# A change to a kernel

A Trainium2 kernel in Tile. Each change is traced through the code before it is run; then its result is given, and at the end why.

## The inputs

From the reference program:

~~~python
kernel_name = 'mk_metaformer_d2_conv_nhwc96_c05b38'
~~~

The reference program's inputs, by name, type and shape:

~~~text
x: float32 [8, 128, 128, 96]
L0_conv_w1: float32 [192, 96]
L0_conv_soa1_scale: float32 [1]
L0_conv_soa1_bias: float32 [1]
L0_conv_cw0: float32 [16, 9, 192, 2]
L0_conv_cw1: float32 [8, 4, 192, 2]
L0_conv_cw2: float32 [24, 13, 192, 2]
L0_conv_sp_w: float32 [48, 96]
L0_conv_bn_gamma: float32 [48]
L0_conv_bn_beta: float32 [48]
L0_conv_bn_mean: float32 [48]
L0_conv_bn_var: float32 [48]
L0_conv_fc1: float32 [36, 144]
L0_conv_mlp_scale: float32 [1]
L0_conv_mlp_bias: float32 [1]
L0_conv_fc2: float32 [576, 36]
L0_conv_w2: float32 [96, 192]
L0_ffn_W1: float32 [384, 96]
L0_ffn_b1: float32 [384]
L0_ffn_W2: float32 [96, 384]
L0_ffn_b2: float32 [96]
L1_conv_w1: float32 [192, 96]
L1_conv_soa1_scale: float32 [1]
L1_conv_soa1_bias: float32 [1]
L1_conv_cw0: float32 [16, 9, 192, 2]
L1_conv_cw1: float32 [8, 4, 192, 2]
L1_conv_cw2: float32 [24, 13, 192, 2]
L1_conv_sp_w: float32 [48, 96]
L1_conv_bn_gamma: float32 [48]
L1_conv_bn_beta: float32 [48]
L1_conv_bn_mean: float32 [48]
L1_conv_bn_var: float32 [48]
L1_conv_fc1: float32 [36, 144]
L1_conv_mlp_scale: float32 [1]
L1_conv_mlp_bias: float32 [1]
L1_conv_fc2: float32 [576, 36]
L1_conv_w2: float32 [96, 192]
L1_ffn_W1: float32 [384, 96]
L1_ffn_b1: float32 [384]
L1_ffn_W2: float32 [96, 384]
L1_ffn_b2: float32 [96]
~~~

## The kernel

This version passes the check below.

~~~python
from contextlib import ExitStack
import numpy as np
import concourse.bass as bass
import concourse.tile as tile
from concourse import mybir
from concourse._compat import with_exitstack
from concourse.masks import make_identity
F32 = mybir.dt.float32
F16 = mybir.dt.float16
F8 = mybir.dt.float8e5
AF = mybir.ActivationFunctionType
ALU = mybir.AluOpType
AX = mybir.AxisListType
PSUM = bass.MemoryType.PSUM
DRAM = bass.MemoryType.DRAM
B, H, W, C = 8, 128, 128, 96
M = 2 * C
NS = 3
SC = 48
RHID = 36
HID = 4 * C
NKW = W // 2 + 1
HH = H // 2
SCALES = ((16, 9), (8, 4), (24, 13))
NHS = sum(h for h, _ in SCALES)
NWS = sum(w for _, w in SCALES)
NG = 2 * NHS
GP = 112
RG = 8
RH = RG // 2
NRG = H // RG
KC = 4
NKC = NKW // KC
UM = 48
NA, NY = 3, 8
LAG = 2
WE = M + SC
SPECTRAL = (
    ("P", 0, 3), ("F", 0, 2), ("F", 6, -1), ("P", 3, 1), ("F", 2, 0), ("P", 4, 0), ("F", 1, 1),
    ("F", 3, 0), ("P", 5, 0), ("P", 1, 2), ("F", 4, 0), ("P", 6, 0), ("F", 5, 0), ("P", 2, 2),
    ("P", 7, 0),
)
SPATIAL = (
    ("S", 0, 3), ("S", 1, 2), ("S", 4, 0), ("S", 3, 1), ("S", 5, 0), ("S", 2, 2), ("S", 6, 0),
    ("S", 7, -1),
)
LAYER_INS = (
    "conv_w1", "conv_soa1_scale", "conv_soa1_bias", "cw", "conv_sp_w", "conv_bn_gamma",
    "conv_bn_beta", "conv_bn_mean", "conv_bn_var", "conv_fc1", "conv_mlp_scale",
    "conv_mlp_bias", "conv_fc2", "conv_w2", "ffn_W1", "ffn_b1", "ffn_W2", "ffn_b2",
)
def _cubic(t, a=-0.75):
    t = abs(t)
    if t <= 1.0:
        return (a + 2) * t**3 - (a + 3) * t**2 + 1.0
    if t < 2.0:
        return a * t**3 - 5 * a * t**2 + 8 * a * t - 4 * a
    return 0.0
def _resize_mat(old, new):
    m = np.zeros((new, old), np.float32)
    for j in range(new):
        s = j * (old - 1) / (new - 1)
        f = int(np.floor(s))
        for k in range(-1, 3):
            m[j, min(max(f + k, 0), old - 1)] += _cubic(s - (f + k))
    return m
def _constants():
    n = np.arange(128)
    ang = 2 * np.pi * ((n[:, None] * n[None, :]) % 128) / 128
    cos, sin = np.cos(ang), np.sin(ang)
    f = np.concatenate([cos[:, :65], -sin[:, 1:64]], 1) / 128
    fwd, inv = [], []
    for p in range(2):
        c, s = cos[:HH, p::2], sin[:HH, p::2]
        fwd.append(np.block([[c, -s], [s, c]]))
        inv.append(np.block([[c.T, s.T], [-s.T, c.T]]))
    d = np.concatenate([cos[:65], -sin[1:64]], 0) * 2 / 128
    d[0] /= 2
    d[64] /= 2
    rh = np.concatenate([_resize_mat(h, H) for h, _ in SCALES], 1).T
    rh = np.concatenate([rh[:, 0::2], rh[:, 1::2]], 1)
    rh2 = np.zeros((GP, 128))
    rh2[:NHS] = rh
    rh2[64:] = rh
    rw = np.concatenate([_resize_mat(w, NKW) for _, w in SCALES], 1).T
    mask = np.zeros((GP, NS))
    at = 0
    for s, (h, _) in enumerate(SCALES):
        for ri in range(2):
            mask[64 * ri + at : 64 * ri + at + h, s] = 1
        at += h
    made = dict(dft=f, fwd=np.stack(fwd, 1), inv=np.stack(inv, 1), idft=d, rh=rh2, rw=rw, mask=mask)
    return {k: np.ascontiguousarray(v, dtype=np.float32) for k, v in made.items()}
def _bc(ap, n):
    p, a = ap.shape
    return ap.unsqueeze(2).to_broadcast([p, a, n])
def _bc_mid(ap, n):
    p, a = ap.shape
    return ap.unsqueeze(1).to_broadcast([p, n, a])
@with_exitstack
def metaformer_kernel(ctx: ExitStack, tc: tile.TileContext, x, cst, layers, out):
    nc = tc.nc
    mm = nc.tensor.matmul
    dram = ctx.enter_context(tc.tile_pool(name="dram", bufs=1, space=DRAM))
    const = ctx.enter_context(tc.tile_pool(name="const", bufs=1))
    pp = ctx.enter_context(tc.tile_pool(name="psum", bufs=4, space=PSUM))
    def bank2(name):
        return pp.tile([128, 2, 512], F32, name=name, tag="d")
    ident = const.tile([128, 128], F32, name="ident")
    make_identity(nc, ident)
    kt = {}
    for k, v in cst.items():
        kt[k] = const.tile(list(v.shape), F32, name=f"k_{k}")
        nc.sync.dma_start(kt[k], v)
    ones = const.tile([128, 128], F32, name="ones")
    nc.vector.memset(ones, 1.0)
    mid = [dram.tile([W, H, C], F32, name=f"mid{b}") for b in range(B)]
    u_d = [dram.tile([NKW, GP, M], F32, name=f"u_d{l}") for l in range(len(layers))]
    a_d = [dram.tile([128, HH, 2, M], F32, name=f"a_d{i}") for i in range(NA)]
    y_d = [dram.tile([128, HH, 2, C], F32, name=f"y_d{i}") for i in range(NY)]
    def small_filters(us, l, p):
        pad = us.tile([NKW, GP - 2 * NHS, M], F32, name="pad", bufs=1)
        nc.gpsimd.memset(pad, 0.0)
        nc.sync.dma_start(u_d[l][:, NHS:64, :], pad)
        cws = []
        for m0 in range(0, M, UM):
            cw = us.tile([NWS, UM, NG], F32, name=f"cw{m0}", bufs=1)
            nc.sync.dma_start(cw, p["cw"][:, m0 : m0 + UM, :])
            cws.append(cw)
        for ri in range(2):
            u = us.tile([NKW, NHS, M], F32, name="u")
            for m0 in range(0, M, 16):
                ps = bank2("ps_u")[:NKW]
                for j in range(2):
                    m1 = (m0 + 8 * j) % UM
                    mm(
                        ps[:, j, : 8 * NHS].rearrange("p (m n) -> p m n", n=NHS),
                        kt["rw"],
                        cws[m0 // UM][:, m1 : m1 + 8, ri * NHS : (ri + 1) * NHS],
                        start=True,
                        stop=True,
                    )
                for j in range(2):
                    dst = u[:, :, m0 + 8 * j : m0 + 8 * j + 8].rearrange("p n m -> p m n")
                    o = ps[:, j, : 8 * NHS].rearrange("p (m n) -> p m n", n=NHS)
                    if j:
                        nc.vector.tensor_copy(dst, o)
                    else:
                        nc.scalar.copy(dst, o)
            nc.sync.dma_start(u_d[l][:, 64 * ri : 64 * ri + NHS, :], u)
    def prepare(us, l, p):
        wt = {}
        def load(name, shape, view, pool=us):
            t = pool.tile(shape, F32, name=f"{name}_{l}" if pool is const else name)
            nc.sync.dma_start(t, view)
            return t
        def kept(name, shape, dtype=F32):
            wt[name] = const.tile(shape, dtype, name=f"{name}_{l}")
            return wt[name]
        def row(v, n):
            return v.partition_broadcast(n)
        K1 = C + 1
        gam = load("gam", [K1, SC], row(p["conv_bn_gamma"], K1))
        bet = load("bet", [K1, SC], row(p["conv_bn_beta"], K1))
        bmu = load("bmu", [K1, SC], row(p["conv_bn_mean"], K1))
        bva = load("bva", [K1, SC], row(p["conv_bn_var"], K1))
        bns = us.tile([K1, SC], F32, name="bns")
        t0 = us.tile([K1, SC], F32, name="bn_t0")
        nc.vector.tensor_scalar(bva, bva, 1e-5, None, ALU.add)
        nc.scalar.activation(t0, bva, AF.Sqrt)
        nc.vector.reciprocal(bns, t0)
        nc.vector.tensor_tensor(t0, bns, bns, ALU.mult)
        nc.vector.tensor_tensor(t0, t0, bva, ALU.mult)
        nc.vector.tensor_scalar(t0, t0, -0.5, 1.5, ALU.mult, ALU.add)
        nc.vector.tensor_tensor(bns, bns, t0, ALU.mult)
        nc.vector.tensor_tensor(bns, bns, gam, ALU.mult)
        nc.vector.tensor_tensor(t0, bmu, bns, ALU.mult)
        raw = us.tile([C, WE], F32, name="raw")
        nc.sync.dma_start(raw[:, :M], p["conv_w1"])
        spw = load("spw", [C, SC], p["conv_sp_w"])
        nc.vector.tensor_tensor(raw[:, M:], spw, bns[:C], ALU.mult)
        fc1g = load("fc1g", [C, RHID], p["conv_fc1"][:C, :])
        fc1s = load("fc1s", [SC, RHID], p["conv_fc1"][C:, :])
        cen = us.tile([C, C], F32, name="cen")
        nc.vector.tensor_scalar(cen, ident[:C, :C], -1.0 / C, None, ALU.add)
        ps = bank2("ps_w")
        mm(ps[:C, 0, :WE], cen, raw, start=True, stop=True)
        mm(ps[:C, 1, :RHID], cen, fc1g, start=True, stop=True)
        w1 = kept("w1", [K1, WE])
        nc.scalar.copy(w1[:C], ps[:C, 0, :WE])
        nc.vector.memset(w1[C:], 0.0)
        nc.vector.tensor_tensor(w1[C:, M:], bet[C:], t0[C:], ALU.subtract)
        nc.scalar.mul(kept("fc1g", [C, RHID]), ps[:C, 1, :RHID], 1.0 / (H * W))
        nc.scalar.mul(kept("fc1s", [SC, RHID]), fc1s, 1.0 / (H * W))
        nc.sync.dma_start(kept("fc2", [RHID, NS * M]), p["conv_fc2"])
        nc.sync.dma_start(kept("mlp_s", [RHID, 1]), row(p["conv_mlp_scale"], RHID))
        nc.sync.dma_start(kept("mlp_b", [RHID, 1]), row(p["conv_mlp_bias"], RHID))
        soa_s = load("soa_s", [128, 1], row(p["conv_soa1_scale"], 128))
        nc.vector.tensor_scalar(kept("dft", [128, 128]), kt["dft"], soa_s, None, ALU.mult)
        dc = kept("dc", [HH, 1])
        nc.sync.dma_start(dc, row(p["conv_soa1_bias"], HH))
        nc.vector.tensor_scalar(dc, dc, 2.0, None, ALU.mult)
        nc.sync.dma_start(kept("w2a", [128, C]), p["conv_w2"][:128, :])
        w2b = kept("w2b", [128, 2 * C])
        nc.vector.memset(w2b, 0.0)
        for i in range(2):
            nc.sync.dma_start(w2b[64 * i : 64 * i + 64, i * C : (i + 1) * C], p["conv_w2"][128:, :])
        def quantised(name, shape, view):
            t = us.tile(shape, F32, name=f"{name}_f")
            nc.sync.dma_start(t, view)
            q = kept(f"{name}_q", shape, F8)
            nc.vector.tensor_copy(q, t, saturate=False)
            return q
        quantised("f1", [C, HID], p["ffn_W1"])
        quantised("f2", [128, HID // 128, C], p["ffn_W2"].rearrange("(k p) c -> p k c", p=128))
        b1q = quantised("b1", [128, HID // 128], p["ffn_b1"].rearrange("(k p) -> p k", p=128))
        b2q = quantised("b2", [128, C], p["ffn_b2"].partition_broadcast(128))
        nc.vector.tensor_copy(kept("b1", [128, HID // 128]), b1q)
        nc.vector.tensor_copy(kept("b2", [128, C], F16), b2q)
        return wt
    with tc.tile_pool(name="us", bufs=2) as us:
        wts = [prepare(us, l, p) for l, p in enumerate(layers)]
        for l, p in enumerate(layers):
            small_filters(us, l, p)
    xTs = [const.tile([C + 1, RG, 128], F32, name=f"xT{i}") for i in range(2)]
    for t in xTs:
        nc.vector.memset(t[C:], 1.0)
    ab = ctx.enter_context(tc.tile_pool(name="ab", bufs=2))
    def rows(ap, g):
        return ap.rearrange("w (s h) c -> w s h c", s=2)[:, :, g * RH : (g + 1) * RH, :]
    def row_stats(xt, eps, tag, want_mean):
        st = ab.tile([128, RG, 6], F32, name=f"st_{tag}")
        for j in range(RG):
            nc.vector.bn_stats(st[:, j, :], xt[:, j, :])
        me, qe, mo, qo = (st[:, :, i] for i in (1, 2, 4, 5))
        dm = ab.tile([128, RG], F32, name=f"dm_{tag}")
        nc.vector.tensor_tensor(dm, me, mo, ALU.subtract)
        mean = None
        if want_mean:
            mean = ab.tile([128, RG], F32, name=f"mean_{tag}")
            nc.vector.scalar_tensor_tensor(mean, dm, 0.5, mo, ALU.mult, ALU.add)
        nc.vector.scalar_tensor_tensor(dm, dm, 0.25, dm, ALU.mult, ALU.mult)
        var = ab.tile([128, RG], F32, name=f"var_{tag}")
        nc.vector.scalar_tensor_tensor(var, qe, C * eps, qo, ALU.add, ALU.add)
        nc.vector.scalar_tensor_tensor(var, var, 1.0 / C, dm, ALU.mult, ALU.add)
        std = ab.tile([128, RG], F32, name=f"std_{tag}")
        nc.scalar.activation(std, var, AF.Sqrt)
        return var, std, mean
    def inverse_std(var, std, tag):
        rs = ab.tile([128, RG], F32, name=f"rs_{tag}")
        nc.vector.reciprocal(rs, std)
        nc.vector.scalar_tensor_tensor(std, rs, -0.5, var, ALU.mult, ALU.mult)
        nc.vector.tensor_tensor(std, std, rs, ALU.mult)
        nc.vector.scalar_tensor_tensor(rs, std, 1.5, rs, ALU.add, ALU.mult)
        return rs
    class Job:
        def __init__(self, l, b):
            self.l, self.b, self.wt = l, b, wts[l]
            self.n = l * B + b
            self.src = x[b] if l == 0 else mid[b]
            self.dst = out[b] if l == len(layers) - 1 else mid[b]
            self.a, self.y = a_d[self.n % NA], y_d[self.n % NY]
    def pixels(jb, g):
        wt = jb.wt
        xt = ab.tile([128, 2, RH, C], F32, name="xt", bufs=3)
        nc.sync.dma_start(xt, rows(jb.src, g))
        yield
        if g == 0:
            jb.gs = ab.tile([C, NRG], F32, name="gs")
            jb.acc = ab.tile([128, 4, SC], F32, name="acc")
        xt = xt.rearrange("p s h c -> p (s h) c")
        var, std, _ = row_stats(xt, 1e-6, "a", False)
        yield
        rs = inverse_std(var, std, "a")
        xn = ab.tile([128, RG, C], F32, name="xn_a")
        nc.gpsimd.tensor_tensor(xn, xt, _bc(rs, C), ALU.mult)
        yield
        pt = bank2("pt_a").rearrange("p a (r t) -> p (a r) t", t=128)[:C]
        for j in range(RG):
            nc.tensor.transpose(pt[:, j, :], xn[:, j, :], ident)
        xT = xTs[g % 2]
        nc.scalar.activation(xT[:C], pt, AF.Copy, accum_out=jb.gs[:, g : g + 1])
        yield
        eos = []
        for i in range(0, RH, 2):
            pw = bank2("pw")[:, :, : 2 * WE]
            for s in range(2):
                for j in range(2):
                    o = pw[:, s, j * WE : (j + 1) * WE]
                    mm(o, xT[:, s * RH + i + j, :], wt["w1"], start=True, stop=True)
            r = ab.tile([128, 2, 2, WE], F32, name="r")
            nc.scalar.activation(r.rearrange("p s j c -> p s (j c)"), pw, AF.Relu)
            xs = ab.tile([128, 2, 2, M], F32, name="xs")
            pv = pw.rearrange("p s (j c) -> p s j c", c=WE)
            nc.vector.tensor_tensor(xs, pv[:, :, :, :M], r[:, :, :, :M], ALU.mult)
            rc = r[:, :, :, M:].rearrange("p s j c -> p (s j) c")
            eo = ab.tile([128, 2, 2, M], F32, name="eo")
            nc.gpsimd.tensor_tensor(eo[:, 0], xs[:, 0], xs[:, 1], ALU.add)
            nc.gpsimd.tensor_tensor(eo[:, 1], xs[:, 0], xs[:, 1], ALU.subtract)
            if g == 0 and i == 0:
                nc.gpsimd.tensor_copy(jb.acc, rc)
            else:
                nc.gpsimd.tensor_tensor(jb.acc, jb.acc, rc, ALU.add)
            eos.append(eo)
            yield
        at = ab.tile([128, RH, 2, M], F32, name="at")
        for i in range(0, RH, 2):
            pa = bank2("pa")[:, :, : 2 * M].rearrange("p e (j m) -> p e j m", m=M)
            for e in range(2):
                mm(pa[:, e], wt["dft"], eos[i // 2][:, e], start=True, stop=True)
            nc.scalar.copy(at[:, i : i + 2].rearrange("p j e m -> p e j m"), pa)
            if i + 2 < RH:
                yield
        nc.sync.dma_start(jb.a[:, g * RH : (g + 1) * RH], at)
        if g == NRG - 1:
            gate(jb)
        yield
    def gate(jb):
        wt = jb.wt
        gsum = ab.tile([C, 1], F32, name="gsum")
        nc.vector.tensor_reduce(gsum, jb.gs, AX.X, ALU.add)
        sacc = ab.tile([128, SC], F32, name="sacc")
        nc.vector.tensor_reduce(sacc, jb.acc.rearrange("p r s -> p s r"), AX.X, ALU.add)
        ps = bank2("ps_g")
        mm(ps[:SC, 0, 0:1], sacc, ones[:, 0:1], start=True, stop=True)
        ssum = ab.tile([SC, 1], F32, name="ssum")
        nc.vector.tensor_copy(ssum, ps[:SC, 0, 0:1])
        ph = ps[:RHID, 1, 0:1]
        mm(ph, wt["fc1g"], gsum, start=True, stop=False)
        mm(ph, wt["fc1s"], ssum, start=False, stop=True)
        hr = ab.tile([RHID, 1], F32, name="hr")
        hm = ab.tile([RHID, 1], F32, name="hm")
        nc.vector.tensor_scalar(hr, ph, 0.0, None, ALU.max)
        nc.vector.scalar_tensor_tensor(hm, hr, wt["mlp_s"], hr, ALU.mult, ALU.mult)
        nc.vector.tensor_tensor(hm, hm, wt["mlp_b"], ALU.add)
        hb = ab.tile([RHID, GP], F32, name="hb")
        nc.vector.tensor_scalar(hb, ones[:RHID, :GP], hm, None, ALU.mult)
        pl = bank2("pl")[:GP]
        mm(pl[:, 0, : 2 * M], hb, wt["fc2"][:, : 2 * M], start=True, stop=True)
        mm(pl[:, 1, :M], hb, wt["fc2"][:, 2 * M :], start=True, stop=True)
        lg = ab.tile([GP, NS, M], F32, name="lg", bufs=1)
        nc.scalar.copy(lg[:, :2, :], pl[:, 0, : 2 * M].rearrange("p (a b) -> p a b", b=M))
        nc.scalar.copy(lg[:, 2, :], pl[:, 1, :M])
        mx = ab.tile([GP, M], F32, name="mx", bufs=1)
        nc.vector.tensor_tensor(mx, lg[:, 0, :], lg[:, 1, :], ALU.max)
        nc.vector.tensor_tensor(mx, mx, lg[:, 2, :], ALU.max)
        nc.vector.tensor_tensor(lg, lg, _bc_mid(mx, NS), ALU.subtract)
        nc.scalar.activation(lg, lg, AF.Exp)
        den = mx
        nc.vector.tensor_tensor(den, lg[:, 0, :], lg[:, 1, :], ALU.add)
        nc.vector.tensor_tensor(den, den, lg[:, 2, :], ALU.add)
        nc.vector.reciprocal(den, den)
        rw = ab.tile([GP, M], F32, name="rw")
        nc.vector.tensor_scalar(rw, lg[:, 0, :], kt["mask"][:, 0:1], None, ALU.mult)
        for s in (1, 2):
            nc.vector.scalar_tensor_tensor(
                rw, lg[:, s, :], kt["mask"][:, s : s + 1], rw, ALU.mult, ALU.add
            )
        nc.vector.tensor_tensor(rw, rw, den, ALU.mult)
        jb.rw = rw
    def kws(k):
        return KC if k < NKC - 1 else KC + 1
    def frequencies(jb, k):
        wt = jb.wt
        n, k0 = kws(k), k * KC
        al = ab.tile([128, KC + 1, 2 * M], F32, name="al")
        ut = ab.tile([GP, KC + 1, M], F32, name="ut")
        av = jb.a.rearrange("k h e m -> h k (e m)")
        nc.sync.dma_start(al[:64, :n], av[:, k0 : k0 + n])
        lo, hi = (1 if k == 0 else 0), min(n, KC)
        if k == 0:
            nc.gpsimd.memset(al[64:, 0, :], 0.0)
        if n > KC:
            nc.gpsimd.memset(al[64:, KC, :], 0.0)
        nc.sync.dma_start(al[64:, lo:hi], av[:, 64 + k0 + lo : 64 + k0 + hi])
        nc.sync.dma_start(ut[:, :n], u_d[jb.l][k0 : k0 + n].rearrange("k n m -> n k m"))
        yield
        nc.gpsimd.tensor_tensor(ut[:, :n], ut[:, :n], _bc_mid(jb.rw, n), ALU.mult)
        if k == 0:
            nc.vector.tensor_scalar(al[:HH, 0, :M], al[:HH, 0, :M], wt["dc"], None, ALU.add)
        yield
        xfs = []
        for j in range(0, n, 2):
            u = min(2, n - j)
            sl = [(i, 0, j + i, 0, 128) for i in range(u)]
            sl += [(u, 64 * i, j + i, 128, 64) for i in range(u)]
            py = bank2("py").rearrange("p a (b e k) -> p (a b) e k", e=2, k=128)
            pf = bank2("pf")
            for e in range(2):
                for t, p0, jj, m0, nm in sl:
                    mm(
                        py[p0 : p0 + nm, t, e, :],
                        al[:, jj, e * M + m0 : e * M + m0 + nm],
                        kt["fwd"][:, e, :],
                        start=True,
                        stop=True,
                    )
            for t, p0, jj, m0, nm in sl:
                for i in range(2):
                    mm(
                        pf[p0 : p0 + nm, i, t * 128 : (t + 1) * 128],
                        ut[64 * i : 64 * i + NHS, jj, m0 : m0 + nm],
                        kt["rh"][64 * i : 64 * i + NHS, :],
                        start=True,
                        stop=True,
                    )
            cf = ab.tile([128, 2, 3, 128], F32, name="cf")
            pr = ab.tile([128, 2, 6, 2, HH], F32, name="pr")
            xf = ab.tile([128, 3, 2, 128], F32, name="xf", bufs=3)
            yv = py.rearrange("p t e (r k) -> p (t e) r k", k=HH)
            xv = xf.rearrange("p t e f -> p (t e) f")
            for t0, t1, q in ((0, 3, 128),) if u == 2 else ((0, 1, 128), (1, 2, 64)):
                cv = cf[:q, :, t0:t1, :].rearrange("p r t f -> p r (t f)")
                nc.scalar.copy(cv, pf[:q, :, t0 * 128 : t1 * 128])
                cr, ci = (cv[:, i, :].rearrange("p (t k) -> p t k", k=HH) for i in range(2))
                te = slice(2 * t0, 2 * t1)
                p0, p1, yq = pr[:q, 0, te], pr[:q, 1, te], yv[:q, te]
                crb = cr.unsqueeze(2).to_broadcast([q, 2 * (t1 - t0), 2, HH])
                nc.vector.tensor_tensor(p0, yq, crb, ALU.mult)
                nc.vector.scalar_tensor_tensor(
                    p1[:, :, 0, :], yq[:, :, 1, :], -1.0, ci, ALU.mult, ALU.mult
                )
                nc.vector.tensor_tensor(p1[:, :, 1, :], yq[:, :, 0, :], ci, ALU.mult)
                nc.gpsimd.tensor_tensor(
                    xv[:q, te],
                    p0.rearrange("p t r k -> p t (r k)"),
                    p1.rearrange("p t r k -> p t (r k)"),
                    ALU.add,
                )
            xfs.append((j, u, xf))
            if j + u != n - 1:
                yield
        zt = ab.tile([128, 2, (KC + 1) * C], F32, name="zt")
        for j, u, xf in xfs:
            pz = bank2("pz")
            for e in range(2):
                o = pz[:, e, :]
                kb = 64 * u
                mm(o[:, : u * C], xf[:kb, u, e, :], wt["w2b"][:kb, : u * C], start=True, stop=False)
                for t in range(u):
                    mm(
                        o[:, t * C : (t + 1) * C],
                        xf[:, t, e, :],
                        wt["w2a"],
                        start=False,
                        stop=t == u - 1,
                    )
            nc.scalar.copy(zt[:, :, j * C : (j + u) * C], pz[:, :, : u * C])
            if j + u != n - 1:
                yield
        pi = bank2("pi")
        for e in range(2):
            mm(pi[:, e, : n * C], kt["inv"][:, e, :], zt[:, e, : n * C], start=True, stop=True)
        yo = ab.tile([128, (KC + 1) * C], F32, name="yo")
        nc.scalar.copy(yo[:, : n * C], pi[:, 0, : n * C])
        yt = ab.tile([128, KC + 1, 2, C], F32, name="yt")
        for s, op in enumerate((ALU.add, ALU.subtract)):
            nc.vector.tensor_tensor(
                yt[:, :n, s, :],
                yo[:, : n * C].rearrange("p (k c) -> p k c", c=C),
                pi[:, 1, : n * C].rearrange("p (k c) -> p k c", c=C),
                op,
            )
        yv = jb.y.rearrange("k h s c -> h k (s c)")
        lo, hi = (1 if k == 0 else 0), min(n, KC)
        yi = yt.rearrange("p k s c -> p k (s c)")
        nc.sync.dma_start(yv[:, k0 : k0 + n], yi[:64, :n])
        nc.sync.dma_start(yv[:, 64 + k0 + lo : 64 + k0 + hi], yi[64:, lo:hi])
        yield
    def tokens(jb, g):
        wt = jb.wt
        v = ab.tile([128, RH, 2, C], F32, name="v", bufs=3)
        nc.sync.dma_start(v, jb.y[:, g * RH : (g + 1) * RH])
        xr = ab.tile([128, 2, RH, C], F32, name="xr", bufs=4)
        nc.sync.dma_start(xr, rows(jb.src, g))
        yield
        pr = bank2("ps_r")
        for s in range(2):
            mm(
                pr[:, s, : RH * C].rearrange("p (h c) -> p h c", c=C),
                kt["idft"],
                v[:, :, s, :],
                start=True,
                stop=True,
            )
        xv = xr.rearrange("p s h c -> p s (h c)")
        nc.vector.tensor_tensor(xv, pr[:, :, : RH * C], xv, ALU.add)
        x8 = xr.rearrange("p s h c -> p (s h) c")
        var, std, mean = row_stats(x8, 1e-5, "c", True)
        yield
        rs = inverse_std(var, std, "c")
        xn = ab.tile([128, RG, C], F32, name="xn_c")
        for j in range(RG):
            nc.vector.tensor_scalar(
                xn[:, j, :], x8[:, j, :], mean[:, j : j + 1], rs[:, j : j + 1],
                ALU.subtract, ALU.mult,
            )
        yield
        pt = bank2("pt_c")[:C]
        for j in range(RG):
            nc.tensor.transpose(pt[:, j // 4, (j % 4) * 128 : (j % 4 + 1) * 128], xn[:, j, :], ident)
        xq = ab.tile([C, 2, 512], F8, name="xq")
        nc.scalar.activation(xq, pt, AF.Copy, saturate=False)
        yield
        h8 = ab.tile([128, 3, 1024], F8, name="h8")
        for k in range(3):
            pm = bank2("pm")
            fk = wt["f1_q"][:, k * 128 : (k + 1) * 128]
            for s in range(2):
                mm(pm[:, s, :], fk, xq[:, s, :], start=True, stop=True)
            y16 = ab.tile([128, 2, 512], F16, name="y16", bufs=3)
            nc.scalar.copy(y16, pm)
            a16 = ab.tile([128, 2, 512], F16, name="a16", bufs=3)
            nc.vector.tensor_scalar(a16, y16, wt["b1"][:, k : k + 1], 0.0, ALU.add, ALU.max)
            nc.gpsimd.tensor_copy(
                h8[:, k, :].rearrange("p (a b) -> p a b", a=2), a16, saturate=False
            )
            yield
        po = bank2("po")
        for j in range(RG):
            for k in range(3):
                mm(
                    po[:, j // 4, (j % 4) * C : (j % 4 + 1) * C],
                    h8[:, k, j * 128 : (j + 1) * 128],
                    wt["f2_q"][:, k, :],
                    start=k == 0,
                    stop=k == 2,
                )
        o16 = ab.tile([128, RG, C], F16, name="o16")
        nc.scalar.copy(o16.rearrange("p (a b) c -> p a (b c)", a=2), po[:, :, : RH * C])
        nc.vector.tensor_tensor(o16, o16, _bc_mid(wt["b2"], RG), ALU.add)
        y = ab.tile([128, 2, RH, C], F32, name="y")
        nc.gpsimd.tensor_tensor(y.rearrange("p s h c -> p (s h) c"), x8, o16, ALU.add)
        nc.sync.dma_start(rows(jb.dst, g), y)
        yield
    stages = {"P": pixels, "F": frequencies, "S": tokens}
    def run(jobs, offset, table):
        at = {}
        n = NRG * len(jobs)
        for t in range(-3, n + max(offset.values()) + 3):
            for stage, step, ahead in table:
                i = t - offset[stage] + ahead
                if not 0 <= i < n:
                    continue
                if step == 0:
                    at[stage, i] = stages[stage](jobs[i // NRG], i % NRG)
                next(at[stage, i])
    for l in range(len(layers)):
        jobs = [Job(l, b) for b in range(B)]
        run(jobs, {"P": 0, "F": NRG + LAG}, SPECTRAL)
        run(jobs, {"S": 0}, SPATIAL)
def kernel(**inputs):
    import concourse.bacc as _bacc
    from concourse.bass_utils import run_bass_kernel_spmd as _run
    nc = _bacc.Bacc("TRN2", target_bir_lowering=False, num_devices=1)
    arrays = {}
    def give(name, a):
        a = np.ascontiguousarray(a)
        arrays[f"in_{name}_dram"] = a
        dt = mybir.dt.from_np(a.dtype)
        return nc.dram_tensor(f"in_{name}_dram", a.shape, dt, kind="ExternalInput").ap()
    x = give("x", np.asarray(inputs["x"]).transpose(0, 2, 1, 3))
    cst = {k: give(f"c_{k}", v) for k, v in _constants().items()}
    layers = []
    for l in range(2):
        p = {}
        for name in LAYER_INS:
            if name == "cw":
                cw = np.zeros((NWS, M, 2, NHS), np.float32)
                hs = ws = 0
                for s, (h, w) in enumerate(SCALES):
                    v = np.asarray(inputs[f"L{l}_conv_cw{s}"])
                    cw[ws : ws + w, :, :, hs : hs + h] = v.transpose(1, 2, 3, 0)
                    hs, ws = hs + h, ws + w
                a = cw.reshape(NWS, M, NG)
            else:
                a = np.asarray(inputs[f"L{l}_{name}"]).T
            p[name] = give(f"L{l}_{name}", a)
        layers.append(p)
    out = nc.dram_tensor("out_0_dram", (B, W, H, C), F32, kind="ExternalOutput").ap()
    with tile.TileContext(nc) as tc:
        metaformer_kernel(tc, x, cst, layers, out)
    r = _run(nc, [arrays], core_ids=[0])
    return np.ascontiguousarray(r.results[0]["out_0_dram"].transpose(0, 2, 1, 3))
~~~

## The check

Each version is built for the chip and then run in the instruction-level simulator with its race detector on. The run must end, and the outputs must be finite and agree with the reference within bounds. A version can fail by a data race, a semaphore race, a deadlock, NaN or inf, wrong values, a read of memory that it has not written, or a refusal by the build. The simulator fills memory that was never written with NaN and refuses most reads of bytes that still belong to an earlier tile. Tile gives a tile its slot at its first write; tiles of one tag take their slots in the order in which the code first writes them, while other ready work may be reordered; a deadlock over slots is found when the kernel is built. The race detector takes semaphore waits and drains, with what follows from them, as order. Queue order serves between TensorE's matmuls and transposes, except in the row-tile case below; on another engine it does not order a compute instruction's write after an earlier compute instruction's read, whatever the distance. It also counts as data races, when nothing orders them, two engines on one PSUM bank and 32-partition quadrant, reads included; two matmuls from different row tiles of one tiling mode into one bank and quadrant; and two Pool instructions in which different Q7 cores both read or both write the same 16 partitions, the cores being counted from each operand's start partition. A wait on an engine's compute instruction covers its earlier compute instructions. Most reads of SBUF or PSUM bytes last written under another tensor's name are refused, padding included.

## Change 1, to the kernel above

~~~diff
--- before.py
+++ after.py
@@ -32,17 +32,14 @@
 KC = 4
 NKC = NKW // KC
 UM = 48
-NA, NY = 3, 8
+NA, NY = 3, 3
 LAG = 2
 WE = M + SC
-SPECTRAL = (
-    ("P", 0, 3), ("F", 0, 2), ("F", 6, -1), ("P", 3, 1), ("F", 2, 0), ("P", 4, 0), ("F", 1, 1),
-    ("F", 3, 0), ("P", 5, 0), ("P", 1, 2), ("F", 4, 0), ("P", 6, 0), ("F", 5, 0), ("P", 2, 2),
-    ("P", 7, 0),
-)
-SPATIAL = (
-    ("S", 0, 3), ("S", 1, 2), ("S", 4, 0), ("S", 3, 1), ("S", 5, 0), ("S", 2, 2), ("S", 6, 0),
-    ("S", 7, -1),
+TICK = (
+    ("P", 0, 3), ("F", 0, 2), ("S", 0, 3),
+    ("F", 6, -1), ("P", 3, 1), ("S", 4, 0), ("F", 2, 0), ("S", 3, 1), ("P", 4, 0), ("S", 5, 0), ("F", 1, 1),
+    ("F", 3, 0), ("P", 5, 0), ("S", 6, 0), ("P", 1, 2), ("F", 4, 0), ("P", 6, 0), ("S", 1, 2), ("F", 5, 0), ("S", 7, 0), ("P", 2, 2),
+    ("S", 2, 2), ("P", 7, 0),
 )
 LAYER_INS = (
     "conv_w1", "conv_soa1_scale", "conv_soa1_bias", "cw", "conv_sp_w", "conv_bn_gamma",
@@ -534,21 +531,18 @@
         nc.sync.dma_start(rows(jb.dst, g), y)
         yield
     stages = {"P": pixels, "F": frequencies, "S": tokens}
-    def run(jobs, offset, table):
-        at = {}
-        n = NRG * len(jobs)
-        for t in range(-3, n + max(offset.values()) + 3):
-            for stage, step, ahead in table:
-                i = t - offset[stage] + ahead
-                if not 0 <= i < n:
-                    continue
-                if step == 0:
-                    at[stage, i] = stages[stage](jobs[i // NRG], i % NRG)
-                next(at[stage, i])
-    for l in range(len(layers)):
-        jobs = [Job(l, b) for b in range(B)]
-        run(jobs, {"P": 0, "F": NRG + LAG}, SPECTRAL)
-        run(jobs, {"S": 0}, SPATIAL)
+    offset = {"P": 0, "F": NRG + LAG, "S": 2 * (NRG + LAG)}
+    jobs = [Job(l, b) for l in range(len(layers)) for b in range(B)]
+    at = {}
+    n = NRG * len(jobs)
+    for t in range(-3, n + offset["S"] + 3):
+        for stage, step, ahead in TICK:
+            i = t - offset[stage] + ahead
+            if not 0 <= i < n:
+                continue
+            if step == 0:
+                at[stage, i] = stages[stage](jobs[i // NRG], i % NRG)
+            next(at[stage, i])
 def kernel(**inputs):
     import concourse.bacc as _bacc
     from concourse.bass_utils import run_bass_kernel_spmd as _run
~~~

### Trace

1. The diff, in its order.
 - `NA, NY = 3, 3`: the DRAM ring `y_d` shrinks from 8 buffers to 3; `a_d` keeps 3.
 - `SPECTRAL` and `SPATIAL` become one table, `TICK`. The P and F entries keep their steps and aheads. S becomes 0(+3), 4(0), 3(+1), 5(0), 6(0), 1(+2), 7(0), 2(+2).
 - `run` and the per-layer loop become one loop over 16 jobs with offsets P 0, F 18, S 36. No tile shape, pool, tag or bank count changes.

2. Constants and step counts.
 - NRG = 128 // 8 = 16, NKW = 65, NKC = 16, and `LAG = 2` gives 18 and 36.
 - `pixels` yields after the load, the stats, `xn`, `xT`, two `eos` rounds, one `at` round and the end, which makes steps 0 to 7.
 - `frequencies` yields after the loads and the multiply, then twice in the `xfs` loop, twice in the `zt` loop, and at the end. With n = 4, `j + u` is 2 and 4, neither of them 3. With n = 5 the values are 2, 4, 5, and 4 is skipped. Either way the steps are 0 to 6.
 - `tokens` has steps 0 to 7: load, stats, `xn`, `xq`, three k rounds, end.
 - Every table entry has a matching yield, so no generator is exhausted. The last S step is i = 255 at t = 291, inside the range that ends at 294.

3. Is the order inside one S group kept? Step 0 runs at t = i+33. Steps 1 and 2 both run at i+34, with 1 earlier in the table. Step 3 runs at i+35, and steps 4, 5, 6, 7 run at i+36 in table order. The sequence is right.

4. Could slots deadlock under the new interleaving?
 - `xr` has 4 buffers. At a tick, S 0 writes group i+3 while i, i+1 and i+2 live; group i-1 ended at step 7 of the previous tick. That is four.
 - `v` has 3 and needs two.
 - `xq` has 2: S 4 of group i comes first, then S 3 writes group i+1 while group i is still read by S 5 and S 6. That is two.
 - `xn_c`, `h8` and the statistics need at most two.
 - Each `bank2` tile is written and consumed inside one step, with at most two at a time (`py`, `pf`) of four.
 - The tags of P, F and S in `ab` do not coincide: `st_a` and `st_c`, for example, and the `pr` in `tokens` is a PSUM tile from `bank2`. No cycle appears.

5. Does the `a` ring hold? P step 7 of job n runs at t = 16n to 16n+15. F step 0 runs at t = i+16, so its first read is at 16n+16, after the last write and the gate. Job n+3 writes the same buffer from 16n+48, while job n's reads end at 16n+31. It closes.

6. Does the merged layer loop break `mid`? S of job 0 writes `mid[0]` in step 7 at t = 36 to 51. P of job 8 (layer 1, b = 0) first reads it at t = 128-3 = 125. F of job 8 reads only `a_d` and `u_d`. S of job 8 reads `mid[0]` from t = 161 and writes `out[0]`. The writer precedes the reader by many ticks, so this is ordered by a tracked dependency.

7. Is `NY = 3` too few in the overwrite direction? F of job n+3 first writes its buffer in step 6 at t = 16(n+3)+19 = 16n+67. S of job n last reads it in step 0 at t = 16n+15+33 = 16n+48. Overwriting is safe.

8. The other direction: has F finished `y` when S starts to read?
 - F step 6 has ahead -1, so `i = t - 18 - 1` and t = i+19. Job 0 writes chunk k = 13 at t = 32, k = 14 at t = 33 and k = 15 at t = 34.
 - S step 0 has ahead +3, so t = i+33. Job 0 reads g = 0 at t = 33 and g = 1 at t = 34.
 - In `TICK`, `("S", 0, 3)` stands before `("F", 6, -1)`. So at t = 33 the S load is issued when only chunks 0 to 13 have been written. At t = 34 chunk 15 is still missing for g = 1. From t = 35 onward, g = 2 and later groups see everything.

9. Does a `tokens` group need all chunks?
 - The load is `nc.sync.dma_start(v, jb.y[:, g * RH : (g + 1) * RH])`: all 128 leading rows of `y_d`, for four h values.
 - The writes go to `yv[:, k0 : k0 + n]` and `yv[:, 64 + k0 + lo : 64 + k0 + hi]`: all 64 h, but only the rows of that chunk. Chunk 14 owns rows 56 to 59 and 120 to 123; chunk 15 owns rows 60 to 64 and 124 to 127.
 - So the g = 0 load of job 0 takes 17 rows, and the g = 1 load takes 9, that no instruction before them in program order writes.

10. Could Tile delay that load until the later writes? Dependencies are built from the accesses as traced. A read traced before a write gives a write-after-read edge: the F stores wait for the load, not the load for the stores. That also means no race arises here, because the pair is ordered, only the wrong way round.

11. What do those rows hold? `y_d[0]` is its own DRAM tile with its own name, and its only writers are the F stores. For job 0 nothing has touched rows 56 to 64 and 120 to 127, so they are never-written memory, which the simulator holds as NaN. If the load is let through, it brings them into `v`, and the matmul with `kt["idft"]` contracts over all 128 partitions, so every pixel of that group would be spoiled. Jobs 1 and 2 meet fresh buffers in the same way. From job 3 on, the same two groups would read rows left by job n-3: finite but stale.

12. Weighing. Slots, the `a` ring, `mid`, and `y` overwriting all close. The `y` read-before-write is certain on every schedule, since it is fixed in program order, and it occurs first at t = 33 with job 0. The forecast is a failure by a read of DRAM rows never written; its visible sign may equally be the NaN that such rows carry. Stale values in later jobs come after it. The deciding distance is 33 against the 35 at which the last chunk is in place.

Verdict before the run: it reads memory that it has not written, or goes out of bounds (chance of passing: 3 in 100).

### Result

The version produced NaN or inf.

~~~text
NonfiniteError: y_d0_97 has 13056 nan elements, 13.28125%
~~~

## Trying a fix

Steps 8, 9 and 11 hold. Job 0's g = 0 load at t = 33 misses 17 rows of `y_d[0]`; each carries 4·2·96 = 768 elements, giving the message's 13056, or 17/128 = 13.28125%. The S offset must place step 0 after chunk 15's store at t = 34.

~~~diff
--- before.py
+++ after.py
@@ -532,5 +532,5 @@
         yield
     stages = {"P": pixels, "F": frequencies, "S": tokens}
-    offset = {"P": 0, "F": NRG + LAG, "S": 2 * (NRG + LAG)}
+    offset = {"P": 0, "F": NRG + LAG, "S": 2 * (NRG + LAG + 1)}
     jobs = [Job(l, b) for l in range(len(layers)) for b in range(B)]
     at = {}
~~~

With S at 38, job n's first `y` load is at t = 16n+35, after its last store at 16n+34. Its last load is at 16n+50, before job n+3 stores at 16n+67, so `NY` = 3 suffices. `mid[0]` is complete at t = 53, before 125, and the loop range follows the offset. Slot lifetimes within S do not change. What remains is a fault of the merged interleaving that the NaN hid, which seems unlikely. Chance of passing: 91 in 100.

The patched version passed the check.

The pass bears out the late S offset as a cure: each job's first `y` load now follows its last store, and the DMA waits for it. All of the change stays, three `y_d` buffers and the single `TICK` included; S gives up two ticks of its overlap with F. No second place needs mending. The patched version was not run on a chip.

## Why change 1 failed

The deciding rule is Tile's: trace order fixes which write a load depends on, so a store traced later only waits for the load. Before the change, all of `SPECTRAL` ran ahead of `SPATIAL` in each layer, with eight `y_d` buffers.

A chip would be harmed: the load would take whatever DRAM held, and the `kt["idft"]` matmul contracts over all 128 rows (not run).

The trace in hindsight. The cause was reached: steps 8 and 9 decided it. Step 12 allowed that the visible sign might be NaN, which it was.

One step is false in part, so the words before the patch that step 11 holds go too far. Step 11 says of job 3 onward "finite but stale". That holds for jobs 3 to 10, 14 and 15. Job 8 reads `mid[0]`, whose first two groups are spoiled, so its own `y` would be NaN, and job 11 would read stale NaN rows from it; jobs 12 and 13 would do so from jobs 9 and 10 (not run).

The result confirms step 11's never-written rows for the first load. The patched version supports steps 4 to 7 on slots, the `a` ring, `mid` and reuse of `y`, with S two ticks later.

To carry over. When separately run stages are merged into one software-pipelined table, compute for each buffer the tick of the last producer store and the first consumer load, counting table order within a tick, and check whether the load needs every chunk or only its own.
